# A change to a kernel

A Trainium2 kernel in Tile. Each change is traced through the code before it is run; then its result is given, and at the end why.

## The inputs

From the reference program:

~~~python
kernel_name = 'mk_conv_attn_hybrid_d2_conv_nchw128_f0ea8f'
~~~

The reference program's inputs, by name, type and shape:

~~~text
x: float32 [4, 128, 64, 64]
L0_conv_w_off: float32 [18, 128, 3, 3]
L0_conv_b_off: float32 [18]
L0_conv_w_mask: float32 [9, 128, 3, 3]
L0_conv_b_mask: float32 [9]
L0_conv_weight: float32 [128, 128, 3, 3]
L0_conv_bias: float32 [128]
L1_attn_rx_theta: float32 [8]
L1_attn_ry_theta: float32 [8]
L1_attn_w_comb: float32 [128, 128]
L1_attn_b_comb: float32 [128]
L1_attn_w1: float32 [512, 8]
L1_attn_b1: float32 [512]
L1_attn_w2: float32 [128, 512]
L1_attn_b2: float32 [128]
L1_attn_g1: float32 [128]
L1_attn_beta1: float32 [128]
L1_attn_g2: float32 [128]
L1_attn_beta2: float32 [128]
L1_ffn_router_w: float32 [128, 8]
L1_ffn_router_b: float32 [8]
L1_ffn_expert_w: float32 [8, 128, 128]
L1_ffn_expert_b: float32 [8, 128]
~~~

## The kernel

This version passes the check below. Parts that the changes do not touch are left out, as marked.

~~~python
import math
from contextlib import ExitStack
import concourse.bass as bass
import concourse.tile as tile
from concourse import mybir
from concourse.masks import make_identity
from concourse._compat import with_exitstack
F32 = mybir.dt.float32
I32 = mybir.dt.int32
F32R = mybir.dt.float32r
AF = mybir.ActivationFunctionType
ALU = mybir.AluOpType
# ... lines 13 to 18 left out
DRAM = bass.MemoryType.DRAM
P = 128
C = 128
HH = 64
WW = 64
NPOS = HH * WW
NBLK = NPOS // P
CH = 512
NCH = NPOS // CH
KK = 9
HEADS = 16
HD = 8
NGRP = 4
# ... lines 32 to 36 left out
ROUND = 12582912.0
LAG = 2
LOTS = ([range(8)], [range(8)], [range(4), range(4, 8)], [[c] for c in range(8)])
# ... lines 40 to 62 stand in the diff
        self.deferred.append((when, emit))
    def flush(self, until=None):
        while self.deferred:
            due = min(self.deferred, key=lambda d: d[0])
            if until is not None and due[0] > until:
                return
            self.deferred.remove(due)
            due[1]()
    def add(self, name, gen, rank, first=False):
        job = dict(name=name, gen=gen, rank=rank, late=not first, ready=self.now, need=None)
        if self._next(job):
            self.queue.append(job)
            self._sort()
    def _sort(self):
        self.queue.sort(key=lambda j: (j["rank"], j["late"]))
    def _next(self, job):
        job["need"] = next(job["gen"], None)
        return job["need"] is not None
    def _run(self, job):
        pe, dve, lat, hold, _ = job["need"]
# ... lines 83 to 89 stand in the diff
        if pe and hold is not None:
            self.bank = end
            self.lock = job if hold else None
        job["ready"] = end + lat if lat >= 0.0 and (pe or lat) else self.now
        self.floor = 0.0
        if not self._next(job):
            self.queue.remove(job)
        job["ready"] = max(job["ready"], self.floor)
    def _fits(self, job, backlog):
        pe, dve, lat, hold, after = job["need"]
        if max(job["ready"], after) > self.now + 0.3:
            return False
        if (dve or not pe) and self.dve - self.now > backlog:
            return False
        return not pe or hold is None or not (
# ... lines 105 to 124 stand in the diff
                j["rank"] = rank
        self._sort()
    def has(self, name):
        return any(j["name"] == name for j in self.queue)
    def force(self, name):
        def begin(job):
            pe, dve, lat, hold, after = job["need"]
            return max(self.now, job["ready"], after, self.dve - 2.0, self.bank if pe else 0.0)
        jobs = [j for j in self.queue if j["name"] == name]
        if self.lock in jobs:
            jobs = [j for j in jobs if j is self.lock or not j["need"][0]]
        elif self.lock is not None:
            jobs = [self.lock]
        job = min(jobs, key=begin)
        self.now = begin(job)
        self.credit = 0.0
        self.flush(self.now)
        self._run(job)
    def gathered(self):
        self.pool = max(self.pool, self.now + 0.3) + 3.9
        return self.pool + 2.8
# ... lines 146 to 151 stand in the diff
            left = [j for j in self.queue if name is None or j["name"] == name]
            if not left:
                return
            job = left[0] if left[0]["need"][3] is None else self.lock or left[0]
            self._run(job)
FREE = -1.0
def need(pe=0.0, dve=0.0, lat=0.0, hold=False, after=0.0):
    return pe, dve, lat, hold, after
def ve(n, ops=1):
    return ops * (0.17 + n / 960.0)
MM256 = 0.44
MM128 = 0.23
def tr(n):
# ... lines 165 to 188 left out
):
    nc = tc.nc
    NB = x.shape[0]
    xf = x.rearrange("b c h w -> b c (h w)")
    of = out.rearrange("b c h w -> b c (h w)")
    cpool = ctx.enter_context(tc.tile_pool(name="const", bufs=1))
    big = ctx.enter_context(tc.tile_pool(name="big", bufs=1))
    work = ctx.enter_context(tc.tile_pool(name="work", bufs=2))
    dram = ctx.enter_context(tc.tile_pool(name="table", bufs=1, space=DRAM))
# ... lines 198 to 200 left out
    beside = Beside()
# ... lines 202 to 208 left out
            return ps_s.tile([P, 2, 512], F32, tag="sc", name=name)[:, 0, :]
# ... lines 210 to 227 left out
    def load(ap, shape, name, late=False):
        t = cpool.tile(shape, F32, name=name)
        fill(t, ap, late)
        return t
# ... lines 232 to 235 left out
    gm = load(gmean, [P, P], "gm")
    NTAB = 2
    tabs = [dram.tile([TW * TW + 1, 2 * C], F32, name=f"tab{i}") for i in range(NTAB)]
    def borders(tab, queue):
        zero = work.tile([P, 4, 4, P], F32, tag="st", name="zero", bufs=NST)
# ... lines 241 to 243 left out
        queue.dma_start(out=tab[TW * TW :], in_=zero[:1, 0])
        for s in (0, TW - 2):
            queue.dma_start(out=tv[s : s + 2].rearrange("y x c -> x y c"), in_=zero)
            queue.dma_start(out=tv[2 : TW - 2, s : s + 2, :], in_=zero[: TW - 4])
    borders(tabs[0], nc.scalar)
    wom_sb = cpool.tile([P, KK, 32], F32, name="wom_sb")
    nc.vector.memset(wom_sb, 0.0)
    nc.scalar.dma_start(out=wom_sb[:, :, :27], in_=wom)
    bom_sb = cpool.tile([P, 1], F32, name="bom_sb")
# ... lines 253 to 259 stand in the diff
    ry_sb = load_bc(ry, HD, "ry_sb", True)
    wcomb_sb = load(wcomb, [P, C], "wcomb_sb", True)
    b1_sb = load(b1, [P, FFN // P], "b1_sb", True)
    w2_sb = load(w2, [P, FFN // P, C], "w2_sb", True)
# ... lines 264 to 271 left out
    ew_sb = load(ew, [P, NE, C], "ew_sb", True)
    eb_sb = load(eb, [NE, C], "eb_sb", True)
    w1_4 = work.tile([32, FFN], F32, tag="f2", name="w1_4", bufs=NF2)
    for i in range(4):
        fill(w1_4[HD * i : HD * (i + 1), :], w1, True)
    is_lo = cpool.tile([32, 1], F32, name="is_lo")
    is_hi = cpool.tile([32, 1], F32, name="is_hi")
    pick = ident[:32, :32].rearrange("p (r l d) -> p l r d", l=2, d=HD)
    w1_h = work.tile([32, FFN], F32R, tag="f2", name="w1_h", bufs=NF2)
# ... lines 281 to 287 left out
        yield need(dve=2 * cost)
        for part in (PI2_A, PI2_B):
            nc.vector.scalar_tensor_tensor(a, n, -part, a, ALU.mult, ALU.add)
        yield need(dve=3 * cost)
        nc.vector.tensor_scalar(n, a, -1.0, -math.pi / 2.0, ALU.mult, ALU.add)
        nc.vector.scalar_tensor_tensor(a, a, -math.pi / 2.0, n, ALU.add, ALU.max)
        yield need(dve=2 * cost)
        nc.vector.tensor_tensor(n, a, a, ALU.mult)
        nc.vector.tensor_scalar(r, n, -SIN[-1], None, ALU.mult)
        yield need(dve=(len(SIN) - 1) * cost)
        for c in SIN[-2::-1]:
            nc.vector.scalar_tensor_tensor(r, r, -c, n, ALU.add, ALU.mult)
        yield need(dve=cost)
        nc.vector.scalar_tensor_tensor(dst, r, -1.0, a, ALU.add, ALU.mult)
    def rsqrt(dst, var, eps, n, tag):
        t = work.tile([P, n], F32, tag=tag, name=tag)
        nc.vector.tensor_scalar(t, var, eps, None, ALU.add)
        beside.later(
# ... lines 306 to 308 left out
    cry = cpool.tile([P, HD], F32, name="cry")
    cry_n = cpool.tile([P, HD], F32, name="cry_n")
    cry_r = cpool.tile([P, HD], F32, name="cry_r")
# ... lines 312 to 318 left out
        for _ in cosine(cry, ry_sb, cry_n, cry_r, 0.0):
            pass
    NFX = 1
# ... lines 322 to 337 stand in the diff
    rdd = parked([HEADS, HD, CH // HD], "rdd", NB)
# ... lines 339 to 348 stand in the diff
            yield need(dve=ve(512))
            nc.vector.bn_stats(st[:, i, :], xc[:, 512 * i : 512 * (i + 1)])
        yield need(dve=0.3, lat=0.3)
        mv = work.tile([P, 2], F32, tag="gn_mv", name=f"gn_mv{b}")
        nc.vector.bn_aggr(mv, st)
        yield need(pe=0.31, dve=0.4, lat=0.3)
# ... lines 355 to 361 left out
        yield need(pe=0.31, dve=0.2, lat=0.2)
        pv = misc(f"gn_pv{b}")
        nc.tensor.matmul(pv[:, 0:1], lhsT=gm, rhs=d, start=True, stop=True)
        rs = work.tile([P, 1], F32, tag="gn_rs", name=f"gn_rs{b}")
# ... lines 366 to 372 stand in the diff
        for ch in range(NBLK // 8):
            yield need(dve=ve(1024), lat=0.3)
            part = xc[:, 1024 * ch : 1024 * (ch + 1)]
            nc.vector.tensor_scalar(part, part, mg, rs, ALU.subtract, ALU.mult)
            if b == 0 and ch == 3:
                tok = spare(f"tok{b}_{ch}").rearrange("p (i c) -> p i c", c=C)[:, :8]
            else:
                tok = work.tile([P, 3, 4 * C], F32, tag="v", name=f"tok{b}_{ch}", bufs=NV)
                tok = tok.rearrange("p k (q c) -> p (k q) c", c=C)[:, :8]
            for i in range(0, 8, 4):
                yield need(pe=tr(4), dve=ve(512), lat=FREE)
# ... lines 384 to 392 left out
            def put(ch=ch, tok=tok):
                for par in range(2):
                    for k in range(2):
                        y0 = 16 * ch + par + 2 - k
                        queue = nc.scalar if b == 0 and par == 1 and ch < 3 else nc.sync
                        queue.dma_start(
                            out=tv[y0 : y0 + 15 : 2, 2 : 2 + WW, k].rearrange("y x c -> x y c"),
                            in_=tok[WW * par : WW * (par + 1)],
                        )
            beside.later(beside.dve, put)
    def offsets(b, xn, idx, wt, rest):
        xn3 = xn.rearrange("p (h w) -> p h w", w=WW)
        HB = NBLK // 2
        def temp(name, n, half):
            return work.tile([P, HB, n], F32, tag="p2", name=f"{name}{b}_{half}", bufs=NP2)
        def products(half, got):
            for n, k in enumerate((4, 0, 1, 2, 3, 5, 6, 7, 8)):
                for top in range(0, 8, 4):
# ... lines 411 to 416 left out
                    for c in range(4):
                        r0 = 32 * half + 8 * c
# ... lines 419 to 426 left out
            oc = work.tile([P, 512], F32, tag="p2", name=f"oc{b}_{half}", bufs=NP2)
            nc.vector.tensor_scalar(oc, po, bom_sb, None, ALU.add)
            yield need(pe=tr(4), dve=ve(432), lat=0.2)
            om = temp("om", 27, half)
            got.append(om)
            pt = misc(f"oc_ps{b}_{half}")
# ... lines 433 to 438 left out
                pt.rearrange("p (i c k) -> p i c k", c=4, k=32)[:, :, :, :27],
            )
        def rows_and_weights(half, om):
# ... lines 442 to 450 stand in the diff
            nc.vector.tensor_scalar(fl, p, ROUND, None, ALU.add)
            nc.vector.tensor_scalar(fl, fl, ROUND, None, ALU.subtract)
            nc.vector.tensor_tensor(up, fl, p, ALU.is_gt)
# ... lines 454 to 464 left out
            nc.vector.tensor_tensor(idx[:, blk, :], ix, of_axis(fl, 1), ALU.add)
            yield need(dve=ve(288))
            nc.vector.tensor_scalar(up, p, -1.0, 1.0, ALU.mult, ALU.add)
            for dy in range(2):
                yield need(dve=ve(144, 3), lat=0.2)
                nc.vector.tensor_tensor(ix, of_axis(p if dy else up, 0), mk, ALU.mult)
                for dx in range(2):
                    nc.vector.tensor_tensor(
                        wt[:, blk, :, 2 * dx + dy], ix, of_axis(p if dx else up, 1), ALU.mult
                    )
        got = []
# ... lines 476 to 479 left out
    def deform(b, tab, idx, wt, rest):
# ... lines 481 to 484 left out
        issued = 0
        def early(n):
            return b == 0 and n < 3 * 12
        def gather(last):
            nonlocal issued
            while issued < len(units) and issued <= last + (4 if early(issued) else 2):
                n = issued
                issued += 1
                _, kg, j = units[n]
# ... lines 494 to 504 left out
        sent = 0.0
        moved = []
        gather(-1)
        for n, (ch, kg, j) in enumerate(units):
# ... lines 509 to 514 left out
            v, landed = ahead.pop(0)
# ... lines 516 to 525 left out
            if b == 0 and ch < 2:
                if n % 12 == 0:
                    while len(summed) < ch:
                        yield need(lat=0.5)
                    sT = big.tile([P, KK, CH], F32, tag="xs", name=f"sT_first{ch}")
                yield need(pe=tr(3), lat=FREE, hold=True)
                pt = misc(f"sT_ps{j}_{kg}")
                for k in range(3):
                    nc.tensor.transpose(pt[:, P * k : P * (k + 1)], v[:, k, :C], ident)
                def move(sT=sT, kg=kg, i=j % 4, pt=pt):
                    nc.vector.tensor_copy(
                        sT[:, 3 * kg : 3 * kg + 3, P * i : P * (i + 1)],
                        pt[:, : 3 * P].rearrange("p (k c) -> p k c", c=P),
                    )
                moved.append(move)
                beside.later(beside.now + 0.8, lambda n=n: gather(n))
                if n % 12 == 11:
                    yield need(pe=0.01, dve=ve(384))
                    moved.pop()()
                    featuring.append(True)
                    beside.add("prepare", convolved(b, ch, sT), 0.5, True)
                    if ch == 0:
                        yield from rest
                continue
# ... lines 550 to 556 stand in the diff
                    in_=v[:, k, :C].rearrange("p (c i) -> p c i", i=32),
                )
            beside.later(beside.dve, lambda n=n: gather(n))
            if j % 4 < 3:
                continue
            while kg == 0 and len(featuring) > 1:
                yield need(lat=1.0)
            def put(ch=ch, kg=kg, tr9=tr9):
                for o in range(4):
                    nc.sync.dma_start(
                        out=smd[ch % 2][:, 3 * kg : 3 * kg + 3, :, o].rearrange(
                            "i k c n -> i (k c) n"
                        ),
                        in_=tr9[32 * o : 32 * (o + 1), :3].rearrange("p k c j t -> p (k c) (j t)"),
                    )
            sent = beside.dve
            beside.later(sent, put)
            if kg == 2:
                while len(summed) < ch if b == 0 else featuring:
                    yield need(lat=1.0)
                featuring.append(True)
                beside.later(
# ... lines 579 to 583 left out
    def convolved(b, ch, sT=None):
# ... lines 585 to 590 left out
        def get(kg):
            for c in range(4):
                nc.sync.dma_start(
                    out=sT[32 * c : 32 * (c + 1), 3 * kg : 3 * kg + 3],
                    in_=smd[ch % 2][:, 3 * kg : 3 * kg + 3, c].rearrange("i k o n -> i k (o n)"),
                )
# ... lines 597 to 622 left out
        yield need(pe=tr(4), dve=ve(512))
# ... lines 624 to 632 left out
    def layer_norm_stats(src, mean, rstd, tag):
        mv = work.tile([P, 4, 2], F32, tag=f"{tag}_mv", name=f"{tag}_mv")
        for i in range(4):
            if i % 2 == 0:
                yield need(dve=2 * (ve(128) + 0.15))
            st = work.tile([P, 6], F32, tag=f"{tag}_st", name=f"{tag}_st", bufs=4)
            nc.vector.bn_stats(st, src[:, i, :])
            nc.vector.bn_aggr(mv[:, i, :], st)
        yield need(dve=0.2, lat=0.2)
# ... lines 642 to 649 left out
    def features(b, ch, x2, mean, rstd):
        yield from layer_norm_stats(x2, mean, rstd, "lt")
        def temp(name, shape=(P, 4 * C), dt=F32):
            return work.tile(list(shape), dt, tag="p2", name=f"{name}{b}_{ch}", bufs=NP2)
        fx, f4 = fxs[ch % NFX]
        xt, a, n, r = temp("xt"), temp("ra"), temp("rn"), temp("rr")
        yield need(dve=ve(128, 4))
        normalized(xt.rearrange("p (i c) -> p i c", c=C), x2, mean, rstd)
        beside.later(
            beside.dve,
            lambda: nc.sync.dma_start(out=xtd[b][ch].rearrange("p i c -> p (i c)"), in_=xt),
        )
        yield need(dve=ve(512, 2))
        a8 = a.rearrange("p (h d) -> p h d", d=HD)
        x8 = xt.rearrange("p (h d) -> p h d", d=HD)
        nc.vector.tensor_tensor(a8, x8, rx_sb[:, None, :].to_broadcast([P, 64, HD]), ALU.add)
        yield from cosine(a, a, n, r, ve(512))
        c8 = a.rearrange("p (j h d) -> p j h d", j=4, d=HD)
        q8 = n.rearrange("p (j h d) -> p j h d", j=4, d=HD)
        yield need(dve=ve(64, 7))
        nc.vector.tensor_tensor(q8[:, :, :, 0], c8[:, :, :, 1], c8[:, :, :, 2], ALU.mult)
        for d in range(3, HD):
            nc.vector.tensor_tensor(q8[:, :, :, 0], q8[:, :, :, 0], c8[:, :, :, d], ALU.mult)
        yield need(dve=ve(64, 7), lat=0.2)
        nc.vector.tensor_tensor(q8[:, :, :, 1], c8[:, :, :, 0], c8[:, :, :, 1], ALU.mult)
        for d in range(2, HD):
            nc.vector.tensor_tensor(q8[:, :, :, d], q8[:, :, :, d - 1], c8[:, :, :, d], ALU.mult)
# ... lines 677 to 683 stand in the diff
        for i in range(4):
            nc.tensor.transpose(pt[:, P * i : P * (i + 1)], n[:, P * i : P * (i + 1)], ident)
        hi, lo = temp("hiT"), temp("loT")
        nc.vector.tensor_copy(hi.bitcast(F32R), pt)
        nc.vector.tensor_tensor(lo.bitcast(F32R), pt, hi, ALU.subtract)
        def put(part, fT):
            kd = kTd[b % 2][ch].rearrange("(h l r d) n -> l r h d n", l=2, r=2, d=HD)
            qd = qTd[b % 2][ch].rearrange("(h r l d) n -> l r h d n", l=2, r=2, d=HD)
            for rep in range(2):
                nc.sync.dma_start(out=kd[part, rep], in_=fT)
                nc.sync.dma_start(out=qd[part, rep], in_=fT)
        beside.later(beside.dve - ve(512), lambda: put(0, hi))
        beside.later(beside.dve, lambda: put(1, lo))
        prepared[b, ch] = beside.dve + 9.0
        featuring.pop(0)
    def prepare(b):
        xs = big.tile([P, KK, CH], F32, tag="xs", name=f"xc{b}")
# ... lines 701 to 708 left out
        yield need(lat=8.0)
        got = []
# ... lines 711 to 723 left out
    def temp2(name, shape=(P, 4, C)):
        return work.tile(list(shape), F32, tag="f2", name=name, bufs=NF2)
    def transposed(src, tag, got):
        yield need(pe=tr(4), dve=ve(512), lat=0.2)
# ... lines 728 to 730 left out
        t = temp2(f"{tag}T", (P, 512))
        nc.vector.tensor_copy(t, pt)
        got.append(t)
    def attention_out(b, ch, r, aT, a4):
        yield need(dve=ve(512))
        nc.vector.tensor_tensor(r, r, bc4(b_comb), ALU.add)
        yield need(dve=ve(512), lat=0.2)
        nc.vector.tensor_tensor(aT, aT, a4.rearrange("p i c -> p (i c)"), ALU.mult)
        for i in range(4):
            if i % 2 == 0:
                yield need(pe=2 * MM128, dve=ve(512) if i else 0.0, lat=0.0 if i else FREE, hold=not i)
            if i == 0:
                po = misc(f"ao_ps{b}_{ch}")
            by_columns(
                po[:, C * i : C * (i + 1)], aT[:, P * i : P * (i + 1)], wcomb_sb, True, True
# ... lines 746 to 749 left out
        yield from layer_norm_stats(r, m, rs, "ln")
        yield need(dve=ve(128, 4))
        normalized(a4, r, m, rs)
        yield need(dve=ve(512, 2), lat=0.2)
        nc.vector.tensor_tensor(a4, a4, bc4(g1), ALU.mult)
        nc.vector.tensor_tensor(a4, a4, bc4(beta1), ALU.add)
    def feed_forward(b, ch, x4, a4):
        z3 = [
            work.tile([P, 4, HD], F32, tag=f"zf{k}", name=f"zf{k}{b}_{ch}") for k in range(3)
        ]
        zf = z3[0]
        yield need(dve=3 * ve(32))
        nc.vector.tensor_copy(zf, a4[:, :, :HD])
        yield from cosine(zf, *z3, ve(32))
        zx = work.tile([P, 4, 4, HD], F32, tag="zx", name=f"zx{b}_{ch}")
        yield need(dve=ve(32, 4), lat=0.2)
        nc.vector.tensor_tensor(zf, zf, cry[:, None, :].to_broadcast([P, 4, HD]), ALU.mult)
# ... lines 767 to 769 left out
        yield need(pe=tr(4), dve=ve(512), lat=0.2)
# ... lines 771 to 775 left out
        zT = work.tile([32, 512], F32R, tag="f2", name=f"zT{b}_{ch}", bufs=NF2)
        nc.vector.tensor_copy(zT, pz[:32, :])
        hT = []
        for f in range(FFN // P):
# ... lines 780 to 782 left out
            h = temp2(f"h{b}_{ch}_{f}", (P, 512))
            nc.vector.tensor_scalar(h, ph, b1_sb[:, f : f + 1], 0.0, ALU.add, ALU.max)
            hT.append(h)
        yield need(dve=ve(512))
        nc.vector.tensor_tensor(a4, a4, bc4(b2), ALU.add)
        for i in range(4):
            for f in range(FFN // P):
                if f % 2 == 0:
                    last = i == 3 and f == 2
                    yield need(pe=2 * MM128, dve=ve(512) if last else 0.0, lat=0.0 if last else FREE, hold=not last)
# ... lines 793 to 798 left out
        nc.vector.tensor_tensor(a4, a4, pf.rearrange("p (i c) -> p i c", c=C), ALU.add)
        m = work.tile([P, 4], F32, tag="ln_m", name=f"m2{b}_{ch}")
        rs = work.tile([P, 4], F32, tag="ln_r", name=f"r2{b}_{ch}")
        yield from layer_norm_stats(a4, m, rs, "ln")
        yield need(dve=ve(128, 4))
        normalized(a4, a4, m, rs)
        yield need(dve=ve(512, 2))
        nc.vector.tensor_tensor(a4, a4, bc4(g2), ALU.mult)
        nc.vector.tensor_tensor(a4, a4, bc4(beta2), ALU.add)
        yield need(dve=ve(512))
        nc.vector.tensor_tensor(x4, x4, a4, ALU.add)
    def experts(b, ch, x4):
        m = work.tile([P, 4], F32, tag="ln_m", name=f"m3{b}_{ch}")
        rs = work.tile([P, 4], F32, tag="ln_r", name=f"r3{b}_{ch}")
        yield from layer_norm_stats(x4, m, rs, "ln")
        yield need(dve=ve(128, 4), lat=0.2)
        u = temp2(f"u{b}_{ch}")
        normalized(u, x4, m, rs)
        got = []
        yield from transposed(u, f"u{b}_{ch}", got)
        uT = got.pop()
# ... lines 820 to 826 left out
        yield need(pe=MM128, dve=ve(128), lat=0.2)
# ... lines 828 to 835 left out
        yield need(pe=tr(1), dve=ve(32, 3), lat=2.0)
# ... lines 837 to 858 left out
        yield need(dve=ve(32, 3), lat=0.2)
# ... lines 860 to 862 left out
        yield need(pe=tr(4), dve=ve(512), lat=0.2)
# ... lines 864 to 878 left out
        for i in range(4):
            ws = [temp2(f"eo{b}_{ch}_{i}_{hf}") for hf in range(2)]
            for hf in range(2):
                for part in range(2):
                    yield need(pe=MM256, dve=ve(512) if part else 0.0, lat=FREE, hold=not part)
                    if part == 0:
                        pe = misc(f"e_ps{b}_{ch}_{i}_{hf}")
                    e0 = 4 * hf + 2 * part
                    by_columns(
                        pe[:, 256 * part : 256 * (part + 1)], uT[:, P * i : P * (i + 1)],
# ... lines 889 to 900 left out
            nc.vector.tensor_tensor(x4[:, i, :], x4[:, i, :], w[:, 0, :], ALU.add)
        got = []
        yield from transposed(x4, f"y{b}_{ch}", got)
        y = got.pop()
        beside.later(
            beside.dve,
            lambda: nc.sync.dma_start(out=of[b, :, CH * ch : CH * (ch + 1)], in_=y),
        )
# ... lines 909 to 926 stand in the diff
            out=a4.rearrange("p i c -> p (i c)"),
            in_=rdd[b][ch].rearrange("h q n -> h (q n)")[:, None, :].to_broadcast([HEADS, HD, CH]),
        )
        yield from attention_out(b, ch, r, aT, a4)
        yield from feed_forward(b, ch, x4, a4)
        yield from experts(b, ch, x4)
# ... lines 933 to 943 stand in the diff
            nc.sync.dma_start(out=partd[g][sc], in_=cu)
            storing.discard((g, sc))
        storing.add((g, sc))
# ... lines 947 to 953 stand in the diff
            nc.vector.transpose(
                out=st[:, :, 2 * pr : 2 * pr + 2, :].rearrange("p o h (q j) -> p o (h q) j", j=32),
# ... lines 956 to 973 stand in the diff
            room[0] -= 1
            emit()
        else:
            asking.append(emit)
    def returned():
        if asking:
# ... lines 980 to 1018 stand in the diff
        while done:
            yield from finish(*done.pop(0))
        active.pop()
    def load_keys(key, slot):
# ... lines 1023 to 1029 stand in the diff
    def load_queries(run):
        b, g, sc = runs[run][:3]
        if run not in queries and (b, sc) in prepared:
            q = work.tile([P, CH], F32R, tag="qT", name=f"qT{run}", bufs=3)
            nc.sync.dma_start(out=q.bitcast(F32), in_=qTd[b % 2][sc][P * g : P * (g + 1)])
            queries[run] = q
            landing[run] = beside.now + 4.0
    def scores(run, t):
        b, g = runs[run][:2]
        ps = [
            ps_s.tile([P, 2, 512], F32, tag="sc", name=f"sc{run}_{t}_{pr}") for pr in range(2)
        ]
        kT, qT = keys[b, g, t // 4][0], queries[run]
# ... lines 1043 to 1050 left out
        es = []
        for pr in range(2):
            e = work.tile([P, 2, 512], F32, tag="e", name=f"e{run}_{t}_{pr}", bufs=6)
            nc.scalar.activation(e, ps[pr], AF.Exp, scale=1.0 / math.sqrt(HD))
            es.append(e)
        return es
# ... lines 1057 to 1085 stand in the diff
            add_run(0, g, sc, new, kind)
        for sc in new:
            add_run(0, g, sc, [*had, *new], FIRST)
    for c in range(2):
        for g in range(NGRP):
# ... lines 1091 to 1094 left out
    opening = len(runs)
    for g in range(2, NGRP):
        extend(g, range(2), [2, 3], MORE)
    for sc in range(4):
# ... lines 1099 to 1112 stand in the diff
        ends.append(ends[-1] + len(r[3]))
    of_batch = {runs[i][0]: ends[i + 1] for i in range(len(runs))}
    touched = {}
# ... lines 1116 to 1123 stand in the diff
            continue
        if len(held) < NCH:
            slot, after = len(held), -1
        else:
            def idle(slot):
                ns = touched[held[slot]]
                coming = [m for m in ns if m >= n]
                return (-min(coming[0] - n, 60) if coming else -60), max(m for m in ns if m < n)
            slot = min(held, key=idle)
            after = idle(slot)[1]
        held[slot] = key
        loads.append((key, slot, after, n))
    def load_next(n, wanted=()):
        for load in loads[:8]:
            key, slot, after, _ = load
            if key[:1] + key[2:] not in prepared or prepared[key[0], key[2]] > beside.now:
                continue
            if any(l[1] == slot for l in loads[: loads.index(load)]):
                continue
            if n > after + (0 if key in wanted else 1):
                loads.remove(load)
                load_keys(key, slot)
    def at_hand(step, n):
# ... lines 1147 to 1154 stand in the diff
            load_next(n, wanted)
        load_queries(run)
        if missing() or run not in queries:
            return False
        early = b == 0 and run < opening + 40
        return not early or max([landing[run]] + [landing[k] for k in wanted]) <= beside.now
    es = []
    n = issued = begun = 0
    beside.rate = 1.0
    with tc.manual_schedule(engines={PE, DVE, SP, POOL}):
        alone.append(True)
        beside.add("prepare", prepare(0), 2)
        while (0, 0) not in prepared:
            beside.force("prepare")
        beside.flush()
        alone.clear()
# ... lines 1171 to 1176 stand in the diff
                    beside.force("prepare")
                else:
                    beside.now += beside.STEP
                    beside.flush(beside.now)
                continue
            run, t = steps[n]
            b, g, sc, ts, kind = runs[run]
            following = runs[run + 1] if run + 1 < len(runs) else None
            at = n - ends[run]
            streaming = run < opening
            for m in (n, n + 1):
                if m < issued and steps[m] in gives:
                    gives.remove(steps[m])
                    turn(es[m - n], *steps[m])
            beside.fills = 3 if run < 12 else 1
            if streaming:
                backlog = 1.5
            else:
                backlog = 0.4 if at >= len(ts) - 3 else 3.2
            if b + 1 < NB:
                share = (n - begun) / (of_batch[b] - 80 - begun)
                beside.rank("prepare", 2 if progress.get(b + 1, 0.0) > share else 0.5)
            beside.step(backlog)
            if issued <= n + LAG and issued < len(steps) and at_hand(issued, n):
                continue
            load_next(n)
            if t == ts[0]:
                if kind in (MORE, LAST):
                    if (g, sc) in storing:
                        beside.flush()
                    cu = work.tile([P, 512], F32, tag="cu", name=f"cu{run}", bufs=NCU)
                    nc.sync.dma_start(out=cu, in_=partd[g][sc])
# ... lines 1209 to 1219 stand in the diff
                    beside.drain("prepare")
                if at == 1:
# ... lines 1222 to 1234 stand in the diff
            if kind in (WHOLE, FIRST):
                cu = work.tile([P, 512], F32, tag="cu", name=f"cu{run}", bufs=NCU)
                nc.vector.tensor_copy(cu, acc)
            else:
                nc.vector.tensor_tensor(cu, cu, acc, ALU.add)
            if kind in (WHOLE, LAST):
# ... lines 1241 to 1243 left out
        alone.append(True)
        beside.drain()
def host_layout(i):
# ... lines 1247 to 1257 left out
    grid = np.stack([gy, gx], -1).reshape(NBLK, P, 18).transpose(1, 0, 2).astype(np.float32)
    ch = np.arange(C)
# ... lines 1260 to 1287 left out
def kernel(**inputs):
# ... lines 1289 to 1294 left out
    for name, t in host_layout(inputs).items():
        arrays[f"in_{name}_dram"] = t
        args.append(
            nc.dram_tensor(
# ... lines 1299 to 1302 left out
    args.append(nc.dram_tensor("out_0_dram", shape, F32, kind="ExternalOutput").ap())
# ... lines 1304 to 1307 left out
~~~

## The check

Each version is built for the chip and then run in the instruction-level simulator with its race detector on. The run must end, and the outputs must be finite and agree with the reference within bounds. A version can fail by a data race, a semaphore race, a deadlock, NaN or inf, wrong values, a read of memory that it has not written, or a refusal by the build. The simulator fills memory that was never written with NaN and refuses most reads of bytes that still belong to an earlier tile. Tile gives a tile its slot at its first write; tiles of one tag take their slots in the order in which the code first writes them, while other ready work may be reordered; a deadlock over slots is found when the kernel is built.

## Change 1, to the kernel above

~~~diff
--- before.py
+++ after.py
@@ -40,23 +40,28 @@
 NP2 = 7
 NV = 3
 NF2 = 11
-NST = 3
+NST = 2
+NET = 3
 NCU = 2
-QW = 12
+QW = HD + 1
 QG = 4 * QW
-QR = HEADS * QW + 24
+QR = HEADS * QW
+VS = 3 * QW
+VW = 4 * VS + 24
 PI2_A = 6.28125
 PI2_B = 2.0 * math.pi - PI2_A
 SIN = (-0.1666666596354223, 0.00833324210801853, -0.00019822735835019672, 2.6347445557912756e-06)
 class Beside:
     STEP = 1.82
-    RATE = 0.44
+    BASE = 1.45
+    RATE = 0.5
     LATE = 0.50
     def __init__(self):
         self.now = self.credit = self.dve = self.pool = self.bank = 0.0
         self.lock = None
         self.rate = self.RATE
         self.fills = 1
+        self.spent = 0.0
         self.queue = []
         self.deferred = []
     def later(self, when, emit):
@@ -83,7 +88,9 @@
         end = self.now
         if pe:
             end = self.now + 0.45 + pe
-            self.credit -= pe
+            self.spent += pe
+            if job["rank"] >= 0:
+                self.credit -= pe
         if dve:
             self.dve = max(self.dve, end + (0.2 if pe else 0.0)) + dve
             end = self.dve
@@ -105,20 +112,32 @@
             self.lock not in (None, job) or (self.lock is None and self.bank > self.now + 0.4)
         )
     def step(self, backlog):
-        self.now += self.STEP
+        self.now += max(self.STEP, self.BASE + self.spent)
+        self.spent = 0.0
         self.flush(self.now)
         self.credit = min(self.credit + self.rate, self.RATE)
         for fills, limit in ((False, min(0.8, backlog)), (True, backlog), (False, backlog)):
-            for _ in range(self.fills if fills else 8):
-                job = next(
-                    (j for j in self.queue
-                     if (j["need"][0] > 0) == fills and self._fits(j, limit)), None
-                )
-                if job is None or (
-                    fills and self.fills == 1 and self.credit - job["need"][0] < -self.LATE
-                ):
+            own = 0
+            for n in range(max(self.fills, 2) if fills else 8):
+                ready = [
+                    j for j in self.queue
+                    if (j["need"][0] > 0) == fills and self._fits(j, limit)
+                ]
+                if fills:
+                    ready = [
+                        j for j in ready
+                        if j["rank"] < 0
+                        and (n == 0 or self.waiting() > 2)
+                        or j["rank"] >= 0
+                        and own < self.fills
+                        and (self.fills > 1 or self.credit - j["need"][0] >= -self.LATE)
+                    ]
+                if not ready:
                     break
-                self._run(job)
+                own += ready[0]["rank"] >= 0
+                self._run(ready[0])
+    def waiting(self):
+        return sum(j["rank"] < 0 for j in self.queue)
     def rank(self, name, rank):
         for j in self.queue:
             if j["name"] == name:
@@ -146,6 +165,8 @@
     def powered(self):
         self.pool = max(self.pool, self.dve + 0.2) + 1.1
         self.floor = self.pool + 0.3
+    def pull(self, name):
+        self._run(next(j for j in self.queue if j["name"] == name))
     def drain(self, name=None):
         while True:
             self.flush()
@@ -253,7 +274,6 @@
     nc.vector.memset(bom_sb, 0.0)
     for c in range(4):
         nc.scalar.dma_start(out=bom_sb[32 * c : 32 * c + 27, :], in_=bom)
-    grid_sb = load(grid, [P, NBLK, 18], "grid_sb")
     wconv_sb = load(wconv, [P, KK, C], "wconv_sb", True)
     bconv_sb = load(bconv.rearrange("o c -> c o"), [P, 1], "bconv_sb", True)
     rx_sb = load_bc(rx, HD, "rx_sb", True)
@@ -322,16 +342,17 @@
     fxs = []
     for i in range(NFX):
         t = big.tile([P, 4, QR], F32, name=f"fx{i}")
-        nc.gpsimd.memset(t, 0.0)
-        h = t[:, :, : HEADS * QW].rearrange("p j (h d) -> p j h d", d=QW)
+        h = t.rearrange("p j (h d) -> p j h d", d=QW)
         nc.gpsimd.memset(h[:, :, :, HD : HD + 1], 1.0)
         fxs.append((t, h))
+    vt = big.tile([P, 4, VW], F32, name="vt")
+    nc.gpsimd.memset(vt, 0.0)
     def parked(shape, name, n=2):
         return [
             [dram.tile(shape, F32, name=f"{name}{i}_{c}") for c in range(NCH)] for i in range(n)
         ]
     x2d = parked([P, 4, C], "x2d", NB)
-    fqd = parked([NGRP, P, 4, QG + 24], "fqd")
+    fqd = parked([NGRP, P, 4, QG], "fqd")
     kTd = parked([P * NGRP, CH], "kTd")
     qTd = parked([P * NGRP, CH], "qTd")
     xtd = parked([P, 4, C], "xtd", NB)
@@ -339,10 +360,6 @@
     atd = parked([NGRP, P, CH], "atd", NB)
     partd = [[dram.tile([P, CH], F32, name=f"part{g}_{c}") for c in range(NCH)] for g in range(NGRP)]
     smd = [dram.tile([32, KK, 4, 4, P], F32, name=f"smd{i}") for i in range(2)]
-    etd = [
-        [[dram.tile([P, 4, 4 * P], F32, name=f"etd{g}_{i}_{kt}") for kt in range(4)] for i in range(2)]
-        for g in range(NGRP)
-    ]
     def group_norm(b, xc, got):
         st = work.tile([P, 8, 6], F32, tag="gn_st", name=f"gn_st{b}")
         for i in range(8):
@@ -366,7 +383,7 @@
         rsqrt(rs, pv[:, 0:1], 1e-5, 1, "gn_t")
         got.extend((mg, rs))
     def spare(name):
-        t = work.tile([P, 4, 4, P], F32, tag="et", name=name, bufs=2)
+        t = work.tile([P, 4, 4, P], F32, tag="et", name=name, bufs=NET)
         return t.rearrange("p r h x -> p (r h x)")
     def corner_table(b, xc, mg, rs, tab):
         tv = tab[: TW * TW].rearrange("(y x) (k c) -> y x k c", x=TW, c=C)
@@ -442,9 +459,11 @@
             blk = slice(HB * half, HB * (half + 1))
             yield need(dve=ve(288, 2))
             mk = temp("mk", KK, half)
+            gr = temp("gr", 18, half)
+            nc.sync.dma_start(out=gr, in_=grid[:, blk, :])
             nc.scalar.activation(mk, om[:, :, 18:27], AF.Exp, scale=-1.0)
             p = om[:, :, 0:18]
-            nc.vector.tensor_tensor(p, p, grid_sb[:, blk, :], ALU.add)
+            nc.vector.tensor_tensor(p, p, gr, ALU.add)
             nc.vector.tensor_scalar(p, p, LO, HI, ALU.max, ALU.min)
             yield need(dve=ve(288, 3))
             fl, up, ix = temp("fl", 18, half), temp("up", 18, half), temp("ix", KK, half)
@@ -550,7 +569,13 @@
             yield need(dve=ve(384))
             if j % 4 == 0:
                 beside.flush(sent)
-                tr9 = work.tile([P, 4, 4, 4, 32], F32, tag="st", name=f"tr{b}_{ch}_{kg}", bufs=NST)
+                if b == 0 and ch < 6 and kg:
+                    tr9 = spare(f"tr{b}_{ch}_{kg}")[:, : 12 * P].rearrange(
+                        "p (k c j t) -> p k c j t", c=4, j=4, t=32
+                    )
+                else:
+                    yield need(after=sent + 4.5)
+                    tr9 = work.tile([P, 3, 4, 4, 32], F32, tag="tr", name=f"tr{b}_{ch}_{kg}", bufs=1)
             for k in range(3):
                 nc.vector.transpose(
                     out=tr9[:, k, :, j % 4, :],
@@ -677,7 +702,7 @@
         beside.later(beside.dve, lambda: nc.gpsimd.tensor_copy(f4[:, :, :, :HD], q8))
         def put_values():
             for g in range(NGRP):
-                nc.sync.dma_start(out=fqd[b % 2][ch][g], in_=fx[:, :, QG * g : QG * (g + 1) + 24])
+                nc.sync.dma_start(out=fqd[b % 2][ch][g], in_=fx[:, :, QG * g : QG * (g + 1)])
         beside.later(beside.dve + 2.0, put_values)
         yield need(pe=tr(4), dve=ve(512, 2))
         pt = misc(f"fT_ps{b}_{ch}")
@@ -909,18 +934,27 @@
     def finish(b, ch):
         x4 = temp2(f"x4_{b}_{ch}")
         nc.sync.dma_start(out=x4, in_=x2d[b][ch])
-        rows = atd[b][ch].rearrange("g (h d) n -> (g h) d n", d=32)
-        aT = temp2(f"aT{b}_{ch}", (P, CH))
-        nc.sync.dma_start(out=aT, in_=rows[:, :HD])
-        rd = work.tile([P, CH // HD], F32, tag="rd", name=f"rd{b}_{ch}")
-        nc.sync.dma_start(out=rd, in_=rows[:, HD].rearrange("h (q n) -> h q n", q=HD))
+        parts = []
+        for i, part in [(ch, 0), *givers[b].get(ch, ())]:
+            rows = atd[b][i].rearrange("g (h d) n -> (g h) d n", d=32)[:, QW * part : QW * (part + 1)]
+            aT = temp2(f"aT{b}_{ch}_{i}", (P, CH))
+            nc.sync.dma_start(out=aT, in_=rows[:, :HD])
+            rd = work.tile([P, CH // HD], F32, tag="rd", name=f"rd{b}_{ch}_{i}", bufs=3)
+            nc.sync.dma_start(out=rd, in_=rows[:, HD].rearrange("h (q n) -> h q n", q=HD))
+            parts.append((aT, rd))
+        aT, rd = parts[0]
         r = temp2(f"r{b}_{ch}")
         nc.sync.dma_start(out=r, in_=xtd[b][ch])
         yield need(lat=4.0)
-        yield need(dve=0.6, lat=0.1)
+        yield need(dve=0.6 + ve(64, len(parts) - 1), lat=0.1)
+        for _, other in parts[1:]:
+            nc.vector.tensor_tensor(rd, rd, other, ALU.add)
         nc.vector.reciprocal(rd, rd)
         yield need(lat=3.5)
         nc.sync.dma_start(out=rdd[b][ch].rearrange("h q n -> (h q) n"), in_=rd)
+        for other, _ in parts[1:]:
+            yield need(dve=ve(512))
+            nc.vector.tensor_tensor(aT, aT, other, ALU.add)
         yield need(lat=6.0)
         a4 = temp2(f"a4_{b}_{ch}")
         nc.sync.dma_start(
@@ -933,11 +967,12 @@
     def park_context(b, g, sc, cu):
         def put():
             nc.sync.dma_start(out=atd[b][sc][g], in_=cu)
-            groups[b, sc] = groups.get((b, sc), 0) + 1
-            if groups[b, sc] == NGRP:
-                done.append((b, sc))
-                if len(active) < 2:
-                    beside.add("finish", finishing(), 1 + len(active))
+            for to in (sc, *gifts[b].get(sc, ())):
+                groups[b, to] = groups.get((b, to), 0) + 1
+                if groups[b, to] == NGRP * (1 + len(givers[b].get(to, ()))):
+                    done.append((b, to))
+                    if len(active) < 2:
+                        beside.add("finish", finishing(), 1 + len(active))
         beside.later(beside.dve, put)
     def park_sums(g, sc, cu):
         def put():
@@ -947,7 +982,11 @@
         beside.later(beside.dve, put)
     def turn(es, run, t):
         b, g, sc = runs[run][:3]
-        kt = t % 4
+        while len(unsent) >= NST:
+            beside.flush()
+            if len(unsent) >= NST:
+                beside.pull("turned")
+        unsent.append(run)
         st = work.tile([P, 4, 4, P], F32, tag="st", name=f"st{run}_{t}", bufs=NST)
         beside.dve = max(beside.dve, beside.now + 0.9)
         for pr in range(2):
@@ -956,18 +995,19 @@
                 in_=es[pr].rearrange("p h (q o i) -> p o (h q) i", o=4, i=32),
             )
             beside.dve += ve(1024)
-        turned = etd[g][sc % 2][kt].rearrange("(o i) r x -> r i o x", i=32)
-        def put():
+        outstanding[run] += 1
+        def move():
+            unsent.remove(run)
+            e = work.tile([P, 4, 4, P], F32, tag="et", name=f"et{run}_{t}", bufs=NET)
             for r in range(4):
                 nc.sync.dma_start(
-                    out=turned[r], in_=st[32 * r : 32 * (r + 1)].rearrange("p o h x -> p o (h x)")
+                    out=e[:, r].rearrange("(o i) h x -> i o (h x)", i=32),
+                    in_=st[32 * r : 32 * (r + 1)].rearrange("p o h x -> p o (h x)"),
                 )
-            turning.discard((g, sc % 2, kt))
-        turning.add((g, sc % 2, kt))
-        beside.later(beside.dve, put)
-    def turned_tile(run, kt):
-        return work.tile([P, 4, 4, P], F32, tag="et", name=f"et{run}_{kt}", bufs=2)
-    room = [2]
+            beside.add("turned", from_turned(run, t, e, beside.now + 6.0), -1)
+        beside.later(beside.dve, lambda: granted(move))
+    unsent = []
+    room = [NET]
     asking = []
     def granted(emit):
         if room[0]:
@@ -980,39 +1020,38 @@
             asking.pop(0)()
         else:
             room[0] += 1
-    def fetch(run, kt):
-        giver = takes[run]
-        g, par = runs[giver][1], runs[giver][2] % 2
-        if (g, par, kt) in turning:
-            beside.flush()
-        e = turned_tile(run, kt)
-        nc.sync.dma_start(
-            out=e.rearrange("p r h x -> p (r h x)"),
-            in_=etd[g][par][kt].rearrange("p r x -> p (r x)"),
+    def window(t, h, part):
+        at = VS * h + QW * (2 - part)
+        return vt[:, t, at : at + 32]
+    def values(run):
+        b, g, sc = runs[run][:3]
+        if run and outstanding[run - 1]:
+            beside.drain("turned")
+        valued.add(run)
+        beside.dve = max(beside.dve, beside.now) + ve(144)
+        nc.vector.tensor_copy(
+            vt[:, :, : 4 * VS].rearrange("p t (h x) -> p t h x", x=VS)[:, :, :, 2 * QW :],
+            keys[b, g, sc][1].rearrange("p t (h d) -> p t h d", d=QW),
         )
-        fetched[run, kt] = e, beside.now + 16.0
-    def from_turned(run, acc):
-        b, g, sc = runs[run][:3]
-        qf = keys[b, g, sc - 1][1]
-        for kt in range(4):
-            while (run, kt) not in fetched:
-                yield need(lat=1.0)
-            e, landed = fetched.pop((run, kt))
-            for half in range(2):
-                yield need(pe=MM256, hold=None, after=landed)
-                for t in (2 * half, 2 * half + 1):
-                    for h in range(4):
-                        nc.tensor.matmul(
-                            acc[32 * h : 32 * (h + 1), P * kt : P * (kt + 1)],
-                            lhsT=qf[:, t, QW * h : QW * h + 32],
-                            rhs=e[:, :, h, 32 * t : 32 * (t + 1)],
-                            start=False, stop=False,
-                        )
-            returned()
+    def from_turned(run, t, e, landed):
+        b, _, sc = runs[run][:3]
+        kt = t % 4
+        part = 1 + gifts[b][sc].index(t // 4)
+        for half in range(2):
+            yield need(pe=MM256, hold=None, after=landed)
+            for q in (2 * half, 2 * half + 1):
+                for h in range(4):
+                    nc.tensor.matmul(
+                        accs[run][32 * h : 32 * (h + 1), P * kt : P * (kt + 1)],
+                        lhsT=window(q, h, part),
+                        rhs=e[:, :, h, 32 * q : 32 * (q + 1)],
+                        start=False, stop=False,
+                    )
+        outstanding[run] -= 1
+        beside.later(beside.now + 0.9, returned)
     keys, queries = {}, {}
-    turning, storing = set(), set()
+    storing = set()
     landing = {}
-    fetched = {}
     groups, done, active = {}, [], []
     def finishing():
         active.append(True)
@@ -1023,7 +1062,7 @@
         b, g, c = key
         k = work.tile([P, CH], F32R, tag=f"kT{slot}", name=f"kT{b}_{g}_{c}", bufs=1)
         nc.sync.dma_start(out=k.bitcast(F32), in_=kTd[b % 2][c][P * g : P * (g + 1)])
-        q = work.tile([P, 4, QG + 24], F32, tag=f"qf{slot}", name=f"qf{b}_{g}_{c}", bufs=1)
+        q = work.tile([P, 4, QG], F32, tag=f"qf{slot}", name=f"qf{b}_{g}_{c}", bufs=1)
         nc.sync.dma_start(out=q, in_=fqd[b % 2][c][g])
         keys[key] = (k, q)
         landing[key] = beside.now + 8.0
@@ -1057,29 +1096,44 @@
     def context(acc, run, t, es):
         b, g, _, ts, _ = runs[run]
         qf = keys[b, g, t // 4][1]
+        wide = run in valued and t == ts[0]
         for h in range(4):
             nc.tensor.matmul(
-                acc[32 * h : 32 * (h + 1), :],
-                lhsT=qf[:, t % 4, QW * h : QW * h + 32],
+                acc[32 * h : 32 * h + (32 if wide else QW), :],
+                lhsT=window(t % 4, h, 0) if wide else qf[:, t % 4, QW * h : QW * (h + 1)],
                 rhs=es[h // 2][:, h % 2, :],
                 start=(t == ts[0]), stop=(t == ts[-1]),
             )
     WHOLE, FIRST, MORE, LAST = range(4)
     runs = []
-    gives, takes, made = set(), {}, {}
-    def add_run(b, g, sc, chunks, kind, take=False, give=False):
-        ts = [
-            4 * c + i for c in chunks for i in range(4)
-            if not (take and c == sc - 1) and not (give and c == sc + 1)
-        ]
-        if give:
-            length = len(ts) + 4
-            for i in range(4):
-                ts.insert((i + 1) * length // 5, 4 * sc + 4 + i)
-                gives.add((len(runs), 4 * sc + 4 + i))
-        if take:
-            takes[len(runs)] = made[b, g, sc - 1]
-        made[b, g, sc] = len(runs)
+    gives = set()
+    giving, valued, accs = set(), set(), {}
+    outstanding = {}
+    gifts = [{} for _ in range(NB)]
+    for b in range(NB):
+        for sc in range(4 if b == 0 else 0, NCH - 1):
+            gifts[b][sc] = tuple(range(sc + 1, min(sc + 3, NCH)))
+    givers = [
+        {
+            to: [(sc, 1 + got.index(to)) for sc, got in gifts[b].items() if to in got]
+            for to in range(NCH)
+        }
+        for b in range(NB)
+    ]
+    def add_run(b, g, sc, chunks, kind):
+        ts = [4 * c + i for c in chunks for i in range(4)]
+        if kind == WHOLE:
+            taken = [i for i, _ in givers[b][sc]]
+            given = [4 * c + i for c in gifts[b].get(sc, ()) for i in range(4)]
+            ts = [t for t in ts if t // 4 not in taken and t not in given]
+            ts.sort(key=lambda t: (t // 4 != sc, t))
+            length = len(ts) + len(given)
+            for k, t in enumerate(given):
+                ts.insert(1 + k * (length - 7) // len(given), t)
+                gives.add((len(runs), t))
+            if given:
+                giving.add(len(runs))
+        outstanding[len(runs)] = 0
         runs.append((b, g, sc, ts, kind))
     def extend(g, had, new, kind):
         for sc in had:
@@ -1099,14 +1153,14 @@
         add_run(0, NGRP - 1, sc, [4, 5], MORE)
     for g in (3, 0, 1, 2):
         for sc in range(4):
-            add_run(0, g, sc, range(6 if g == 3 else 4, 8), LAST, False, sc == 3 and g != 3)
+            add_run(0, g, sc, range(6 if g == 3 else 4, 8), LAST)
         for sc in range(4, 8):
-            add_run(0, g, sc, range(NCH), WHOLE, sc > 4 or g != 3, sc < 7)
+            add_run(0, g, sc, range(NCH), WHOLE)
     for b in range(1, NB):
         for part in LOTS[b]:
             for g in range(NGRP):
                 for sc in part:
-                    add_run(b, g, sc, range(NCH), WHOLE, sc > 0, sc < NCH - 1)
+                    add_run(b, g, sc, range(NCH), WHOLE)
     steps = [(run, t) for run, r in enumerate(runs) for t in r[3]]
     ends = [0]
     for r in runs:
@@ -1116,8 +1170,6 @@
     for n, (run, t) in enumerate(steps):
         b, g, sc = runs[run][:3]
         touched.setdefault((b, g, t // 4), []).append(n)
-        if run in takes and n in (ends[run], ends[run + 1] - 1):
-            touched.setdefault((b, g, sc - 1), []).append(n)
     loads, held = [], {}
     for n, key in sorted((n, k) for k, ns in touched.items() for n in ns):
         if key in held.values():
@@ -1147,8 +1199,6 @@
         run, t = steps[step]
         b, g, sc = runs[run][:3]
         wanted = [(b, g, t // 4)]
-        if run in takes and step == ends[run]:
-            wanted.append((b, g, sc - 1))
         def missing():
             return any(l[0] in wanted and l[3] <= step for l in loads)
         if missing():
@@ -1171,6 +1221,8 @@
         while n < len(steps):
             if issued < len(steps) and issued <= n + LAG and at_hand(issued, n):
                 es.append(scores(*steps[issued]))
+                if steps[issued][0] in giving and steps[issued][0] not in valued:
+                    values(steps[issued][0])
                 issued += 1
             elif issued <= n:
                 if beside.has("prepare"):
@@ -1209,11 +1261,14 @@
                 if run == opening:
                     beside.rate = beside.RATE
                 acc = ps_a.tile([P, 512], F32, tag="acc", name=f"acc{run}")
+                accs[run] = acc
+                if run == 0:
+                    nc.vector.memset(acc, 0.0)
                 if not beside.has("prepare") and b + 1 < NB and (b + 1, 0) not in prepared:
                     beside.rate = beside.RATE
                     begun = n
                     beside.add("prepare", prepare(b + 1), 2)
-            if at == len(ts) - 1:
+            if at == len(ts) - 1 and outstanding[run]:
                 beside.drain("turned")
             if following:
                 if following[0] != b and at == 0:
@@ -1222,13 +1277,8 @@
                     load_queries(run + 1)
                     if len(ts) <= 8 and run + 2 < len(runs):
                         load_queries(run + 2)
-                if run + 1 in takes and at == len(ts) - 5:
-                    for kt in range(4):
-                        granted(lambda r=run + 1, kt=kt: fetch(r, kt))
             context(acc, run, t, es.pop(0))
             n += 1
-            if at == 0 and run in takes:
-                beside.add("turned", from_turned(run, acc), -1)
             if at < len(ts) - 1:
                 continue
             beside.dve = max(beside.dve, beside.now + 1.9) + ve(512)
~~~

### Trace

1. Hunks in order.
- Constants: `NST` 3→2, `NET = 3`, `QW` 12→9, so `QG`=36, `QR`=144, `VS`=27, `VW`=132.
- `Beside`: pacing, `spent`, several filler jobs per step, `pull`.
- `grid_sb` is dropped. A `gr` tile of tag "p2" is loaded by DMA.
- `fx` loses its padding and memset. `vt` [P,4,132] is new and zeroed. `fqd` is narrowed and `etd` removed.
- `spare` gets `NET` slots. `tr9` moves from "st" to `spare` or to tag "tr" with `bufs=1`.
- `finish` sums up to three `aT`/`rd` pairs; "rd" has `bufs=3`.
- `park_context` counts gifts.
- `turn` sends SBUF to SBUF into tag "et". `fetch` and `takes` go; `values`, `window` and a new `from_turned` arrive.
- `context` writes 9 rows per head, or 32 when wide.
- The run tables are rebuilt, and `acc` is memset for run 0.

2. Are all of `fx`'s bytes written without the memset? 16 heads × 9 = 144 columns. Column 8 of each head gets 1.0, and `f4[:, :, :, :HD]` gets `q8`. `QG * g : QG * (g + 1)` ends at 144 for g=3. This closes.

3. Window bounds: the largest start is h=3, part 0: 81+18=99, end 131 ≤ 132. Part 0 puts the values in rows 0–8, zeros in 9–26, and the next head's first five values in 27–31. Part 1 has zeros in 0–8, values in 9–17, zeros after. Part 2 has zeros in 0–17, values in 18–26, zeros after. `finish` reads rows `QW * part : QW * (part + 1)`, at most row 26, so rows 27–31 are never used. The tail 108–131 is zero from `nc.gpsimd.memset(vt, 0.0)`.

4. Run tables, batch 0. sc=4: gifts (5,6), 24 plain tiles plus 8 given, L=32, last given at 1+7*25//8=22. sc=5: chunk 4 taken, gifts (6,7), L=28, last at 19. sc=6: chunks 4 and 5 taken, gift (7), L=24, last at 13. sc=7: chunks 5 and 6 taken, 24 tiles. Chunk 7 gets key chunks 5 and 6 as gifts and computes 4 itself, so each key chunk counts once. Chunk 6 gets 4 as part 2 and 5 as part 1, which matches `1 + got.index(to)`. In `park_context`, chunk 6 needs 4*(1+2)=12 counts: four from each of runs 4, 5, 6.

5. Does `vt` hold the right chunk? `values(run)` runs when the first scores of a giving run are issued, and the sort puts `4*sc` first, so `keys[b,g,sc]` is at hand. If run-1 still owes turned tiles, `beside.drain("turned")` emits their matmuls before the copy. By then n is within two steps of the end and the last given index (22 of 32) has been turned. The wide first matmul reads `window(0, h, 0)` after the copy.

6. Can a turned matmul use `accs[run]` before it exists? The first given index is 1, turned at the earliest with n at index 0. Its job has `landed` = now+6.0 and is queued only after the DVE time, while the lag allows only a step or two before `accs[run] = acc`. `pull` needs two unsent tiles, and the previous run was drained. No such order appears.

7. Bookkeeping: with two unsent tiles after `flush()`, room is 0, so three "et" tiles are out, each with a queued job, and `pull` finds one. Two pulls run both halves, then `returned` passes the room on and `unsent.remove(run)` frees an entry. The "st" slot's readers are then already emitted. At the end of a run `drain("turned")` loops through `flush`, so the last context with `stop` follows all gifts.

8. `tr9`: 12*128 = 3*4*4*32 = 1536, so the rearrangement fits. Before a new tile `beside.flush(sent)` emits the previous `put`, so one slot is enough. Later `[:3]` and `k` below 3 fit.

9. `gr`: written by DMA, read once by the add and dead before `fl`, `up`, `ix`. `om`, `mk`, `gr` are three, below the later five (`om`, `mk`, `fl`, `up`, `ix`). No new "p2" peak inside that generator.

10. `finish`: x4, three aT and r are five "f2" tiles, against three at that point before; the extra two die before `a4`. "rd" has three slots for up to three tiles. Could two finishes overlap in their first part? The second's SP loads would then wait on slots freed by the first's later SP store. Completions come at separate parks, a run of 24 or more steps apart, and the store follows within about 8 units. A backlog could defeat that; the printed lines do not force one. A possible deadlock stays open.

11. PSUM: narrow matmuls write rows 0–8 of each 32, but `nc.vector.tensor_copy(cu, acc)` reads all 128. Run 0 is covered by `nc.vector.memset(acc, 0.0)`. Run 1 has a new `acc` tile, no memset and no wide matmul, so rows 9–31 come from the slot's earlier content. With one slot that content is finite: zeros, later a giving run's sums. The Trainium skill's PSUM page says a start matmul clears bits, not data, so it stays. `finish` reads those rows only from giving runs, whose first matmul is wide and starts all 32. Values are safe. Whether the simulator counts those rows as an earlier tile's bytes is the serious question; the slot count of `ps_a` is in left-out lines.

12. The new DMA: `e[:, r].rearrange("(o i) h x -> i o (h x)", i=32)` is an SBUF destination whose second dim steps 32 partitions. The Trainium skill's DMA page says that on the chip such a pattern builds but mis-addresses, taking partitions from dim 0 only. It also says that neuron-cc rejects only the plain transposed form. The check is the simulator; if it indexes flat, block o lands at partition 32o+i, which is the intended full transpose. Source element counts agree: 32×4×512. This remains a second open risk.

13. Space per partition: st −8192, et +8192, tr +6144, grid −2304, vt +2112, fx −1152, eight `qf` −8×576=−4608, rd +256. Net +448 bytes. The total cannot be formed.

14. Weighing: the arithmetic, slot order and gift counting close. Three risks stay: unwritten accumulator rows from run 1 on (G), the partition-stepping destination (G or F), and overlap of finishes (D). The riskiest new access is the full read of `acc`; the run-0 memset keeps its data finite if there is one slot, and the wide start covers every row that is later used. The forecast leans to a pass, with a read of another tile's bytes as the first rival.

Verdict before the run: it passes the check (chance of passing: 60 in 100).

### Result

The version deadlocked.

~~~text
DeadlockException: Deadlock detected!
Tile rd0_7_7_36458 (needed by I-36459, InstDMACopy from kernel.py::943) is waiting for a slot of tag 'rd' of pool 'work' (bufs=3); all of that tag's slots are held by rd0_6_4_36223, rd0_6_5_36227, rd0_6_6_36219.
Tile st87_11_36536 (needed by I-36537, InstStreamTranspose from kernel.py::993) is waiting for a slot of tag 'st' of pool 'work' (bufs=2); all of that tag's slots are held by st87_10_36484, st87_9_36408.
Tile e87_12_0_36576 (needed by I-36577, InstActivation from kernel.py::1093) is waiting for a slot of tag 'e' of pool 'work' (bufs=6); all of that tag's slots are held by e87_11_0_36502, e87_11_1_36504, e87_17_0_36532, e87_17_1_36534, e87_18_0_36557, e87_18_1_36559.
If the tiles on a line above must be live at the same time, raise bufs= for their tag or give some of them another tag.
  line 1354, in kernel: with _tile.TileContext(nc) as tc:
~~~

## Trying a fix

Step 10 left this overlap open. `rd0_7_7` is requested at line 943 while `rd0_6_6`, `rd0_6_4` and `rd0_6_5` hold `bufs=3`, before chunk 6's store frees them. The run 87 `st` and `e` waits likely follow. A repair must admit one gathering `finish` at a time.

~~~diff
--- before.py
+++ after.py
@@ -933,4 +933,5 @@
         )
     def finish(b, ch):
+        gathering.append(True)
         x4 = temp2(f"x4_{b}_{ch}")
         nc.sync.dma_start(out=x4, in_=x2d[b][ch])
@@ -956,4 +957,7 @@
             yield need(dve=ve(512))
             nc.vector.tensor_tensor(aT, aT, other, ALU.add)
+        gathering.pop()
+        if done and len(active) < 2:
+            beside.add("finish", finishing(), 1 + len(active))
         yield need(lat=6.0)
         a4 = temp2(f"a4_{b}_{ch}")
@@ -972,5 +976,5 @@
                 if groups[b, to] == NGRP * (1 + len(givers[b].get(to, ()))):
                     done.append((b, to))
-                    if len(active) < 2:
+                    if len(active) < 2 and not gathering:
                         beside.add("finish", finishing(), 1 + len(active))
         beside.later(beside.dve, put)
@@ -1054,7 +1058,8 @@
     landing = {}
     groups, done, active = {}, [], []
+    gathering = []
     def finishing():
         active.append(True)
-        while done:
+        while done and not gathering:
             yield from finish(*done.pop(0))
         active.pop()
~~~

A second `finish` can request its `rd` and `aT` tiles only after the first has emitted its `rdd` store and all its adds, so three `rd` slots suffice and no space is added. A chunk left in `done` is taken when the gatherer releases, or when a worker ends, and nobody polls, so `drain` cannot spin. Five early `f2` tiles beside a worker in its feed-forward reach about 11 of 11. The unwritten `acc` rows and the partition-stepping DMA were never reached by the failed build and weigh most. Chance of passing: 57 in 100.

The patched version was refused by the build.

~~~text
ValueError: I-8870: the build refuses the DMA traced at kernel.py:1007. Dim 1 of its destination access pattern on et42_20_8869, [[2048, 32], [65536, 4], [1, 512]] ([step, count] in elements), steps 32 partitions, but only dim 0's step may select partitions of SB. Step partitions in dim 0 only: reorder the other side of the copy instead, or issue one DMA for each step of dim 1.
  line 1361, in kernel: r = _run(nc, [arrays], core_ids=[0])
~~~

### A second try, on top of the first

The first fault is gone: the build now gets past the slot deadlock and shows one that it hid. Step 12 noted the pattern. In `move`, `e[:, r].rearrange("(o i) h x -> i o (h x)", i=32)` puts `i` first, stepping 2048 over 32 partitions, and `o` second, stepping 65536, which is 32 rows of 2048 elements. Putting `o` first on the destination would move the source's partitions to a dim behind `o` instead, so here one DMA per pair of `r` and `o` is used: source `st[32 * r : 32 * (r + 1), o]`, destination partitions from `32 * o`. The other printed SBUF sides slice partition blocks. Step 11's related gap is mended too: runs outside `giving`, except run 0, read rows of `acc` that they never wrote, so they take the same memset.

~~~diff
--- before.py
+++ after.py
@@ -1005,8 +1005,9 @@
             e = work.tile([P, 4, 4, P], F32, tag="et", name=f"et{run}_{t}", bufs=NET)
             for r in range(4):
-                nc.sync.dma_start(
-                    out=e[:, r].rearrange("(o i) h x -> i o (h x)", i=32),
-                    in_=st[32 * r : 32 * (r + 1)].rearrange("p o h x -> p o (h x)"),
-                )
+                for o in range(4):
+                    nc.sync.dma_start(
+                        out=e[32 * o : 32 * (o + 1), r],
+                        in_=st[32 * r : 32 * (r + 1), o],
+                    )
             beside.add("turned", from_turned(run, t, e, beside.now + 6.0), -1)
         beside.later(beside.dve, lambda: granted(move))
@@ -1268,5 +1269,5 @@
                 acc = ps_a.tile([P, 512], F32, tag="acc", name=f"acc{run}")
                 accs[run] = acc
-                if run == 0:
+                if run not in giving:
                     nc.vector.memset(acc, 0.0)
                 if not beside.has("prepare") and b + 1 < NB and (b + 1, 0) not in prepared:
~~~

Each of the sixteen DMAs moves 32 partitions of 512 elements between equal shapes, and together they fill all of `e` once. No tile or space is added. Each memset precedes a run's first start matmul, which overwrites rows 0 to 8 and leaves zeros in the other rows; giving runs start all 32 rows. The new risks are four times as many DMAs on the SP queue per turned tile and added waits of the PE on the memset. Left-out lines and numerical agreement stay unproven. Chance of passing: 72 in 100.

The patched version passed the check.

The runs confirm that the slot deadlock and the partition-stepping destination are gone; the patched version was not run on a chip. The patch cures both for the check, giving up the overlap of two gathering phases. The `acc` memset was not tested alone.

Two statements need correcting. "before chunk 6's store frees them": the store frees `rd0_6_6` only, and the adds free the others. "must admit one": more slots for `rd`, which the message itself offers, are another way, not tried here.

## Why change 1 failed

A tile waits for a slot of its tag, as the first message states, so where the releases that it needs are queued behind that wait, the cures include a `bufs` that covers every job that can hold tiles across a yield, another tag for some of the tiles, or keeping such jobs apart. Here the waiting load of `rd0_7_7` stands on the SP queue, whose order the code fixes, ahead of chunk 6's `rdd` store. That the copies freeing `st87_9` and `st87_10` wait behind it too, and that chunk 6's adds wait on the DVE queue behind the transpose into `st87_11`, is inferred from the code and the three lines of the message. Before the change a `finish` took one "rd" tile from a pool with `bufs=2`, and at most two jobs ran.

The second rule comes from the build's refusal and the Trainium skill's DMA page: in an SBUF access pattern, dim 0 alone selects partitions. Before the change the turned tile passed through `etd` in DRAM, where such a step is an ordinary address step.

On a chip. The build stops while the instructions are being ordered, so no program exists and nothing reaches a chip.

The trace in hindsight. Step 10 asked the right question but leaned on "Completions come at separate parks, a run of 24 or more steps apart". Parks alone do not set when a finish starts: with two jobs active a chunk waits in `done`, and `while done: yield from finish(*done.pop(0))` starts it whenever either job ends its last. Chunks 0 to 3 of the last group are parked just before, after runs of 16 steps each. Step 10 did say that a backlog could defeat its "about 8 units", which is what `_fits` does when it holds DVE work back, but it set this aside because the printed lines do not force one. Step 14 listed this risk last.

Step 12 named the faulty destination and the right rule, but left it to how the simulator would index. The second run was refused by the build before any simulation. Step 11's concern stays open for the change as written: neither failing run reached the simulator, and the patched version zeroes `acc` in each run outside `giving`.

To carry over. When a generator job takes several tiles of one tag and yields before freeing them, multiply that number by the jobs allowed at once and compare it with `bufs`. If it is larger, look for the release queued behind the second job's first write on a hand-ordered queue. When a copy moves from DRAM to SBUF, check that no dim after the first steps partitions.
